# A change to a kernel

A Trainium2 kernel in raw Bass. Each change is traced through the code before it is run; then its result is given, and at the end why.

## The inputs

From the reference program:

~~~python
kernel_name = 'mk_adaln_d2_jaxref_r8_c3ef0d'
~~~

The reference program's inputs, by name, type and shape:

~~~text
L0_attn_x: float32 [8, 512, 128]
L0_attn_Wqkv: float32 [128, 384]
L0_attn_bqkv: float32 [384]
L0_attn_Wout: float32 [128, 128]
L0_attn_bout: float32 [128]
L0_ffn_w_gate: float32 [352, 128]
L0_ffn_w_up: float32 [352, 128]
L0_ffn_w_down: float32 [128, 352]
L0_c: float32 [8, 128]
L0_wmod: float32 [128, 768]
L1_attn_w_qkv: float32 [384, 128]
L1_attn_b_qkv: float32 [384]
L1_attn_w1_write: float32 [64, 128]
L1_attn_w2_write: float32 [64, 128]
L1_attn_w1_read: float32 [64, 128]
L1_attn_w2_read: float32 [64, 128]
L1_attn_w_out: float32 [128, 128]
L1_attn_b_out: float32 [128]
L1_attn_decay_logits: float32 [16]
L1_attn_bias_scale: float32 [16]
L1_ffn_w1_w: float32 [512, 128]
L1_ffn_w1_s: float32 [512]
L1_ffn_w2_w: float32 [512, 128]
L1_ffn_w2_s: float32 [512]
L1_ffn_h1_w: float32 [512, 512]
L1_ffn_h1_s: float32 [512]
L1_ffn_h2_w: float32 [512, 512]
L1_ffn_h2_s: float32 [512]
L1_ffn_w3_w: float32 [128, 512]
L1_ffn_w3_s: float32 [128]
L1_c: float32 [8, 128]
L1_wmod: float32 [128, 768]
~~~

## The kernel

This version passes the check below. Parts that the changes do not touch are left out, as marked.

~~~python
from contextlib import ExitStack
import concourse.bass as bass
import numpy as np
from concourse import mybir
F32 = mybir.dt.float32
F16 = mybir.dt.float16
BF16 = mybir.dt.bfloat16
I32 = mybir.dt.int32
ACT = mybir.ActivationFunctionType
ALU = mybir.AluOpType
AX = mybir.AxisListType
ds = bass.ds
P = 128
B, T, D = 8, 512, 128
NT = T // P
FF = 352
FB = FF // 16
HID = 512
NO = HID // P
H, DH = 16, 8
NL = 6
EPS = 1e-5
FP4_MAX = 6.0
BELOW_ONE = 1.0 - 2.0 ** -24
ROUND_HALF = 1.5 * 2.0 ** 22
PI = (0, 0, 0, 1, 1, 2)
PJ = (1, 2, 3, 2, 3, 3)
class Seq:
    def __init__(self, reg, s):
        self.reg, self.s = reg, s
    def __add__(self, n):
        return Seq(self.reg + n, self.s + n)
    def __sub__(self, n):
        return Seq(self.reg - n, self.s - n)
    def __mul__(self, n):
        return self.reg * n
class Count:
    def __init__(self, nc, ctx, name, turned=None, dma=False):
        self.sem, self.n, self.dma = ctx.enter_context(nc.semaphore(name)), 0, dma
        self.starts, self.ends = {}, {}
        if turned is not None:
            turned.append(self)
    def begin(self, b):
        self.s = b.s
        self.starts[b.s] = self.n
    def end(self):
        self.ends[self.s] = self.n
    def __call__(self, inst, n=1):
        inst.then_inc(self.sem, n)
        self.n += n
        return self, self.n
    def whole(self, b):
        return (self, self.ends[b.s]) if b.s in self.ends else None
    def part(self, b, k):
        return (self, self.starts[b.s] + k) if b.s in self.starts else None
    def zero(self):
        self.n = 0
        self.starts.clear()
        self.ends.clear()
def wait(eng, *marks):
    latest = {}
    for m in marks:
        if m is not None and m[1] > 0:
            latest[m[0]] = max(latest.get(m[0], 0), m[1])
    for c, n in latest.items():
        eng.wait_ge(c.sem, n)
def weave(main, side=(), every=1, steps=1):
    side = iter(side)
    for n, _ in enumerate(main):
        for _ in range((n + 1) * steps // every - n * steps // every):
            next(side, None)
    for _ in side:
        pass
def tiles(ap, n=NT):
    return ap.rearrange("p (t c) -> p t c", t=n)
def over(ap, n):
    return ap.rearrange("p (o c) -> p o c", o=1).to_broadcast([ap.shape[0], n, ap.shape[1]])
def each(ap, n):
    return ap.rearrange("p (c o) -> p c o", o=1).to_broadcast([ap.shape[0], ap.shape[1], n])
def build(nc, t, out, phases=4):
    pe, dve, act, pool, sp = nc.tensor, nc.vector, nc.scalar, nc.gpsimd, nc.sync
    ctx = ExitStack()
    with ctx:
        def sb(name, cols, dt=F32, rows=P, at=ctx):
            return at.enter_context(nc.sbuf_tensor(name, [rows, cols], dt))[:, :]
        bank = [ctx.enter_context(nc.psum_tensor(f"bank{i}", [P, 512], F32))[:, :] for i in range(8)]
        s_gate = ctx.enter_context(nc.semaphore("s_gate"))
        gates = [0]
        s_arrive = ctx.enter_context(nc.semaphore("s_arrive"))
        s_go = [(e, ctx.enter_context(nc.semaphore(f"s_go{i}"))) for i, e in enumerate((pe, dve, act, pool))]
        def turn(counts):
            for e, _ in s_go:
                e.drain().then_inc(s_arrive, 1)
            sp.wait_ge(s_arrive, len(s_go))
            for c in counts:
                if c.n and c.dma:
                    sp.wait_ge(c.sem, c.n)
            for c in counts:
                if c.n:
                    sp.sem_clear(c.sem)
                c.zero()
            sp.sem_clear(s_arrive)
            for e, go in s_go:
                sp.sem_inc(go, 1)
            for e, go in s_go:
                e.wait_ge(go, 1)
                e.sem_clear(go)
        def gate():
            gates[0] += 5
            for e in (pe, dve, act, pool, sp):
                e.drain().then_inc(s_gate, 1)
            for e in (pe, dve, act, pool, sp):
                e.wait_ge(s_gate, gates[0])
        X = sb("X", B * T)
        ident = sb("ident", P)
# ... lines 116 to 118 left out
        chan = {n: sb(n, B) for n in ("ca0", "sa0", "ca1", "sa1", "cb1", "sb1")}
        row = {n: sb(n, B * D) for n in ("ga1", "bg1", "gb1")}
# ... lines 121 to 125 left out
        with pre:
            LX = Count(nc, ctx, "LX")
            LW = Count(nc, ctx, "LW")
            G = Count(nc, ctx, "preG")
            V = Count(nc, ctx, "preV")
            A = Count(nc, ctx, "preA")
            M = Count(nc, ctx, "preM")
# ... lines 133 to 169 left out
            for l in range(2):
                for b in range(B):
                    k = 1 + (l * B + b) % 4
                    if (l * B + b) >= 4:
                        wait(pe, last[k])
                    mm = M(pe.matmul(bank[k], cs[l][:, b:b + 1].to_broadcast([P, P]), wmod[l][:, 2 * D:6 * D], start=True, stop=True))
                    wait(act, mm)
# ... lines 177 to 179 left out
            for l in range(2):
                mm = M(pe.matmul(bank[5][:, l * D:(l + 1) * D], bv[l].to_broadcast([P, P]), wo[l], start=True, stop=True))
            wait(dve, mm, last[k], last[1 + (k - 2) % 4], loaded)
            for l in range(2):
                v = V(dve.tensor_tensor(bvo[l], bank[5][:, l * D:(l + 1) * D], bout[l], ALU.add))
# ... lines 185 to 195 left out
            v = V(dve.tensor_tensor(tiles(row["gb1"], B), tiles(row["gb1"], B), over(w3s, B), ALU.mult))
            wait(sp, loaded, x_in)
            gate()
        def norm_steps(b, V, G, xh, free):
            Xb = X[:, ds(b * T, T)]
            for i in range(NT):
                v = V(dve.bn_stats(stats[:, i * 6:i * 6 + 6], Xb[:, i * D:(i + 1) * D]))
            yield
            wait(dve, v)
            for i in range(NT):
                v = V(dve.bn_aggr(mv[:, 2 * i:2 * i + 2], stats[:, i * 6:i * 6 + 6]))
            wait(dve, v)
            v = V(dve.tensor_scalar(ve, tiles(mv)[:, :, 1], EPS, None, ALU.add))
            wait(pool, v)
            g = G(pool.tensor_tensor(rstd, ve, neghalf[:, 0:NT], ALU.pow))
            yield
            yield
            wait(dve, g, *free)
            for i in range(NT):
                v = V(dve.tensor_scalar(xh[:, i * D:(i + 1) * D], Xb[:, i * D:(i + 1) * D], mv[:, 2 * i:2 * i + 1], rstd[:, i:i + 1], ALU.subtract, ALU.mult))
                if i % 2:
                    yield
            return v
        def norm_rows(*args):
            steps = norm_steps(*args)
            while True:
                try:
                    next(steps)
                except StopIteration as end:
                    return end.value
        def run_pairs(counts, first, body, last):
            first(Seq(0, 0))
            turn(counts)
            with nc.Fori(0, B // 2 - 1) as i:
                body(Seq(i * 2, 0))
                body(Seq(i * 2 + 1, 1))
                turn(counts)
            body(Seq(B - 2, 0))
            last(Seq(B - 1, 1))
        ph, turned = ExitStack(), []
        with ph:
            SCALE = float(D) ** -0.5
            VA, GA_, PA, AA = (Count(nc, ph, n, turned) for n in ("1VA", "1GA", "1PA", "1AA"))
            VB, GB_, PB, AB = (Count(nc, ph, n, turned) for n in ("1VB", "1GB", "1PB", "1AB"))
            LW = Count(nc, ph, "1LW")
# ... lines 241 to 246 left out
            E_ = [sb(f"E{i}", T, at=ph) for i in range(2)]
            PT = sb("PT", NT * T, at=ph)
# ... lines 249 to 255 left out
            gate()
            def stage_a(b):
                p = b.s % 2
                for c in (VA, GA_, PA, AA):
                    c.begin(b)
                v = norm_rows(b, VA, GA_, xh[p], [PA.whole(b - 2)])
                yield
                wait(pe, v, AA.whole(b - 1))
                for i in range(NT):
                    m = pe.transpose(psT[:, i * P:(i + 1) * P], xh[p][:, i * P:(i + 1) * P], ident)
                m = PA(m)
                yield
                wait(dve, m, PA.whole(b - 2))
                v = VA(dve.tensor_scalar(hT[p], psT, chan["ca0"][:, ds(b.reg, 1)], chan["sa0"][:, ds(b.reg, 1)], ALU.mult, ALU.add))
                yield
                wait(pe, v, VA.whole(b - 1), AA.whole(b - 1))
                mq = PA(pe.matmul(psQ, wqkv[:, 0:D], hT[p], start=True, stop=True))
                mk = PA(pe.matmul(psK, wqkv[:, D:2 * D], hT[p], start=True, stop=True))
                for i in range(NT):
                    m = pe.matmul(psT[:, i * P:(i + 1) * P], hT[p][:, i * P:(i + 1) * P], wqkv[:, 2 * D:3 * D], start=True, stop=True)
                    mv_ = PA(m)
                yield
                wait(dve, mq, PB.whole(b - 2))
                VA(dve.tensor_scalar(qT[p], psQ, bq[:, 0:1], SCALE, ALU.add, ALU.mult))
                wait(act, mk, PB.whole(b - 2))
                AA(act.activation(kT[p], psK, ACT.Identity, bias=bq[:, 1:2]))
                wait(act, mv_)
                AA(act.activation(v_[p], psT, ACT.Copy))
                for c in (VA, GA_, PA, AA):
                    c.end()
            def stage_b(b):
                p = b.s % 2
                for c in (VB, GB_, PB, AB):
# ... lines 289 to 296 left out
                def scores(a):
                    wait(pe, exp[a - 2] if a >= 2 else AB.whole(b - 1))
                    if a == 0:
                        wait(pe, VA.whole(b), AA.whole(b))
                    sm[a] = PB(pe.matmul(psS[a % 2], qT[p][:, a * P:(a + 1) * P], kT[p], start=True, stop=True))
                scores(0)
                for a in range(NT):
# ... lines 304 to 306 left out
                    if a == 0:
                        wait(dve, AB.whole(b - 1))
                    v = VB(dve.tensor_reduce(nm[:, a:a + 1], psS[a % 2], AX.X, ALU.max, negate=True))
                    wait(act, v)
# ... lines 311 to 343 left out
                yield
                wait(dve, m, rs, GB_.whole(b - 1))
                for a in range(NT):
                    v = VB(dve.scalar_tensor_tensor(Y[:, a * D:(a + 1) * D], psY[:, a * D:(a + 1) * D], rsum[:, a:a + 1], row["ga0"][:, ds(b * D, D)], ALU.mult, ALU.mult))
# ... lines 348 to 354 left out
            gate()
        def fp4(V, src, dst, n, tmps, free):
            amax, scale, inv, u, w = (x[:, 0:c] for x, c in zip(tmps, (n, n, n, n * 16, n * 16)))
            wait(dve, *free)
# ... lines 359 to 377 left out
        ph, turned = ExitStack(), []
        with ph:
            FP = 3 * P
            LW, VW, PW, AW = (Count(nc, ph, n) for n in ("2LW", "2VW", "2PW", "2AW"))
            VA, GA_, PA, AA = (Count(nc, ph, n, turned) for n in ("2VA", "2GA", "2PA", "2AA"))
            VB, GB_, PB, AB = (Count(nc, ph, n, turned) for n in ("2VB", "2GB", "2PB", "2AB"))
# ... lines 384 to 411 left out
            gate()
            def stage_a(b):
                p = b.s % 2
                for c in (VA, GA_, PA, AA):
                    c.begin(b)
                v = norm_rows(b, VA, GA_, xh[p], [PA.whole(b - 2)])
                yield
                wait(pool, v, VA.whole(b - 1))
                g = GA_(pool.tensor_tensor(tiles(hm), tiles(xh[p]), over(row["cb0"][:, ds(b * D, D)], NT), ALU.mult))
                yield
                wait(dve, g)
                v = VA(dve.tensor_tensor(tiles(hm), tiles(hm), over(row["sb0"][:, ds(b * D, D)], NT), ALU.add))
                wait(dve, v)
                v = fp4(VA, hm, xq, T // 16, tmps, [PA.whole(b - 1)])
                yield
                wait(pe, v, AA.whole(b - 1))
                for i in range(NT):
                    m = pe.transpose(psT[:, i * P:(i + 1) * P], xq[:, i * P:(i + 1) * P], ident)
                m = PA(m)
                wait(act, m, PA.whole(b - 2))
                a = AA(act.activation(xqT[p], psT, ACT.Copy))
                yield
                wait(pe, a, AA.whole(b - 1), VA.whole(b - 1))
                sil, prod = [], []
                for i in range(NT):
                    if i >= 2:
                        wait(pe, sil[i - 2], prod[i - 2])
                    mg = PA(pe.matmul(psG[i % 2][:, 0:FF], xqT[p][:, i * P:(i + 1) * P], wT["wg"][:, 0:FF], start=True, stop=True))
                    mu = PA(pe.matmul(psU[i % 2][:, 0:FF], xqT[p][:, i * P:(i + 1) * P], wT["wu"][:, 0:FF], start=True, stop=True))
                    wait(act, mg, prod[i - 2] if i >= 2 else VA.whole(b - 1))
                    sil.append(AA(act.activation(g_[i % 2], psG[i % 2][:, 0:FF], ACT.Silu)))
                    wait(dve, mu, sil[i], VB.whole(b - 2))
                    prod.append(VA(dve.tensor_tensor(h_[p][:, i * FP:i * FP + FF], psU[i % 2][:, 0:FF], g_[i % 2], ALU.mult)))
                    yield
                for c in (VA, GA_, PA, AA):
                    c.end()
            def stage_b(b):
                p = b.s % 2
                for c in (VB, GB_, PB, AB):
                    c.begin(b)
                Xb = X[:, ds(b * T, T)]
                ev, down = [], []
                for j in range(2):
                    v = fp4(VB, h_[p][:, j * 2 * FP:(j + 1) * 2 * FP], hq[:, j * 2 * FP:(j + 1) * 2 * FP], 2 * FP // 16, tmps, [VA.whole(b), PB.whole(b - 1)])
                    yield
                    for i in (2 * j, 2 * j + 1):
                        wait(pe, v, ev[i - 2] if i >= 2 else AB.whole(b - 1))
                        for k in range(3):
                            m = pe.transpose(psH[i % 2][:, k * P:(k + 1) * P], hq[:, i * FP + k * P:i * FP + (k + 1) * P], ident)
                        m = PB(m)
                        wait(act, m, down[i - 2] if i >= 2 else PB.whole(b - 1))
                        ev.append(AB(act.activation(hqT[i % 2], psH[i % 2][:, 0:FP], ACT.Copy)))
                        yield
                        wait(pe, ev[i])
                        if i == 0:
                            wait(pe, VB.whole(b - 1))
                        for k in range(3):
                            m = pe.matmul(psY[:, i * D:(i + 1) * D], hqT[i % 2][:, k * P:(k + 1) * P], wT["wd"][:, k * P:(k + 1) * P], start=k == 0, stop=k == 2)
                        down.append(PB(m))
                        yield
                wait(dve, down[3], GB_.whole(b - 1))
                v = VB(dve.tensor_tensor(tiles(Y), tiles(psY), over(row["gb0"][:, ds(b * D, D)], NT), ALU.mult))
                wait(pool, v)
                GB_(pool.tensor_tensor(Xb, Xb, Y, ALU.add))
                for c in (VB, GB_, PB, AB):
                    c.end()
# ... lines 478 to 483 left out
        ph, turned = ExitStack(), []
        with ph:
            SCALE = float(DH) ** -0.5
            HH, NR, KX = H // 2, NL * H, T * (NT - 1) // 2
            R1, R2 = 3 * DH, 3 * DH + 3 * NL
            LW, VW, GW, AW = (Count(nc, ph, n) for n in ("3LW", "3VW", "3GW", "3AW"))
            VA, GA_, PA, AA = (Count(nc, ph, n, turned) for n in ("3VA", "3GA", "3PA", "3AA"))
            VB, GB_, PB, AB = (Count(nc, ph, n, turned) for n in ("3VB", "3GB", "3PB", "3AB"))
            DW = Count(nc, ph, "3DW", turned, dma=True)
            DR = [Count(nc, ph, f"3DR{f}", turned, dma=True) for f in range(2)]
            scr = {n: nc.dram_tensor(f"scr_{n}", [2, k, r, w], F16, kind="Internal").ap()
# ... lines 495 to 502 left out
            VH = DH + 1
# ... lines 504 to 508 left out
            W = sb("W", H * P, at=ph)
            Dq, Dk = sb("Dq", T, rows=NR, at=ph), sb("Dk", KX, rows=NR, at=ph)
            QO = [sb(f"QO{f}", HH * T, F16, at=ph) for f in range(2)]
            KA = [sb(f"KA{f}", HH * KX, F16, at=ph) for f in range(2)]
            KB = [sb(f"KB{f}", HH * T, F16, at=ph) for f in range(2)]
            KC = [sb(f"KC{f}", HH * T, F16, at=ph) for f in range(2)]
            E_ = [sb(f"3E{i}", T, at=ph) for i in range(3)]
            PT = [sb(f"3PT{i}", NT * (NT + 1) // 2 * P, at=ph) for i in range(4)]
# ... lines 517 to 538 left out
            for a in range(1, NT):
                g = GW(pool.iota(Dk[:, off[a]:off[a + 1]], pattern=[[-1, P * a]], base=P * a, channel_multiplier=0, **flag))
            wait(act, ld)
            AW(act.activation(lg, lg, ACT.Sigmoid))
            a_ = AW(act.activation(lgc, lgc, ACT.Sigmoid))
# ... lines 544 to 562 left out
            gate()
            def stage_a(b, scored):
                p = b.s % 2
                for c in (VA, GA_, PA, AA, DW, *DR):
# ... lines 567 to 571 left out
                yield
                wait(pe, v, VA.whole(b - 1), AA.whole(b - 1))
                for i in range(NT):
                    m = pe.transpose(psA[:, i * P:(i + 1) * P], xh[:, i * P:(i + 1) * P], ident)
# ... lines 576 to 580 left out
                for j in range(2):
                    wait(pe, free)
                    m = PA(pe.matmul(psA, wqkv[:, j * D:(j + 1) * D], hT[:, 1:T + 1], start=True, stop=True))
                    yield
                    wait(dve, m, GA_.whole(b - 1))
                    free = VA(dve.tensor_scalar(x32[j], psA, bqk[:, j:j + 1], -SCALE if j == 0 else 1.0, ALU.add, ALU.mult))
                    yield
# ... lines 588 to 595 left out
                yield
                wait(act, m, scored.get((b.s - 2, "v")))
                free = AA(act.activation(vv[p][:, 0:NT * H * VH].rearrange("p (i h e) -> p i h e", i=NT, h=H)[:, :, :, 0:DH],
                                         psA.rearrange("p (i h e) -> p i h e", i=NT, h=H), ACT.Copy))
                vs = free
                mult = []
                for s in range(8):
# ... lines 603 to 608 left out
                    yield
                    wait(act, m, mult[s - 2] if s >= 2 else GA_.whole(b - 1))
                    free = AA(act.activation(cp[s % 2], psA[:, 0:4 * NR], ACT.Copy))
                    wait(pool, free)
                    mult.append(GA_(pool.tensor_tensor(M[:, s * 2 * NR:(s + 1) * 2 * NR], cp[s % 2][:, 0:2 * NR], cp[s % 2][:, 2 * NR:4 * NR], ALU.mult)))
                    if s == 1:
                        wait(sp, lo, vs, *(r.whole(b - 2) for r in DR))
                        DW(sp.dma_start(scr["std"][p].rearrange("k p t -> p k t"), rows_of(std, 4)), 16)
                        for r in range(1, NT):
# ... lines 618 to 634 left out
                for _ in range(3):
                    for out_, x_, y_ in ((nh, rn, rn), (nh, nh, n2)):
                        wait(pool, GA_(pool.tensor_tensor(out_, x_, y_, ALU.mult)))
                    wait(pool, GA_(pool.tensor_scalar(nh, nh, -0.5, 1.5, ALU.mult, ALU.add)))
                    g = GA_(pool.tensor_tensor(rn, rn, nh, ALU.mult))
                    wait(pool, g)
# ... lines 641 to 645 left out
                for j in range(2):
# ... lines 647 to 655 left out
                    yield
                    wait(dve, a, GA_.whole(b - 1))
                    if j == 0:
                        for r in range(1, NT):
# ... lines 660 to 670 left out
                def fetch(f, what):
                    by_head = lambda x, k: x[p][k].rearrange("(d h) t -> d h t", h=H)[:, f * HH:(f + 1) * HH, :]
                    for dst, n, r0, rows, kinds in what:
                        for k, kind in enumerate(kinds):
                            last = DR[f](sp.dma_start(dst[f][r0 + k * rows:r0 + (k + 1) * rows, :].rearrange("p (h t) -> p h t", h=HH), by_head(scr[n], kind)), 16)
                    return last
                for_qk = ((QO, "std", 0, DH, (0, 0, 1)), (KA, "kx", 0, DH, (0, 1, 0)), (KB, "std", 0, DH, (2, 3, 2)))
                for_lines = ((QO, "dq", R1, NL, (0, 0, 1)), (QO, "raw", R2, NL, (0, 0, 1)),
                             (KA, "dk", R1, NL, (0, 1, 0)), (KC, "raw", R2, NL, (2, 3, 2)))
                wait(sp, d, scored.get((b.s - 1, 0)))
                fetch(0, for_qk)
                wait(sp, g, free)
# ... lines 683 to 695 left out
            NU = len(units)
            blocks = [(a, k) for u in units for a in u for k in range(a + 1)]
            first_of = [sum(a + 1 for v in units[:x] for a in v) for x in range(NU)]
            def stage_b(bs, scored):
                exp, tr, ev, sc_, fin, inc, tw, av = ({} for _ in range(8))
                last = {}
                mark = last.get
                def at(g):
                    return bs[g // H], g % H
                def places(u):
                    return [(a, i * P) for i, a in enumerate(units[u % NU])]
                def width(u):
                    return sum(a + 1 for a in units[u % NU]) * P
                def scores(u):
                    b, h = at(u // NU)
                    f, hh = divmod(h, HH)
                    wait(pe, exp.get(u - 3))
                    if hh == 0 and u % NU == 0:
                        wait(pe, ready[b.s, f] if b.s else None)
                    ps = psS[u % 3]
                    for a, c in places(u):
# ... lines 717 to 725 left out
                def incidences(g):
                    b, h = at(g)
                    f, hh = divmod(h, HH)
                    wait(pe, mark("psI"))
                    if hh == 0:
                        wait(pe, ready[b.s, f] if b.s else None)
                    for a in range(NT):
                        c = hh * T + a * P
                        m = pe.matmul(psI[:, a * P:(a + 1) * P], QO[f][:, c:c + P], KC[f][:, c:c + P], start=True, stop=True)
                    inc[g] = PB(m)
                def weigh(g):
                    h = g % H
                    wait(dve, inc[g])
                    tw[g] = last["psI"] = VB(dve.tensor_tensor(tiles(tW[g % 2]), tiles(psI), over(W[:, h * P:(h + 1) * P], NT), ALU.mult))
                def softmax(u):
# ... lines 741 to 744 left out
                    for a, c in places(u):
                        if a:
                            wait(dve, fin.get(u - NU))
                            low[a] = VB(dve.tensor_reduce(mo[:, a:a + 1], ps[:, c:c + P * a], AX.X, ALU.min))
                    wait(dve, exp.get(u - 3))
                    for a, c in places(u):
                        wait(dve, low.get(a))
                        own = ps[:, c + P * a:c + P * (a + 1)]
                        n = NT * (u // NU % 2) + a
                        fin[u] = VB(dve.tensor_tensor_reduce(out=own, in0=own, in1=tW[g % 2][:, a * P:(a + 1) * P], scale=1.0,
                                                             scalar=mo[:, a:a + 1] if a else 1e30, op0=ALU.add, op1=ALU.min, accum_out=nm[:, n:n + 1]))
                    wait(act, fin[u], tr.get(u - 3))
                    for a, c in places(u):
                        n = NT * (u // NU % 2) + a
                        exp[u] = AB(act.activation(E_[u % 3][:, c:c + P * (a + 1)], ps[:, c:c + P * (a + 1)], ACT.Exp, bias=nm[:, n:n + 1], scale=-1.0))
                def turn_exp(u):
                    wait(pe, exp[u], ev.get(u - 2))
                    for c in range(0, width(u), P):
                        m = pe.transpose(psP[u % 2][:, c:c + P], E_[u % 3][:, c:c + P], ident)
                    tr[u] = PB(m)
                def keep_exp(u):
                    g, c = u // NU, first_of[u % NU] * P
                    wait(act, tr[u], av.get(g - 4))
                    ev[u] = AB(act.activation(PT[g % 4][:, c:c + width(u)], psP[u % 2][:, 0:width(u)], ACT.Copy))
                def values(g, k):
                    b = at(g)[0]
                    if k == 0:
                        wait(pe, ev[NU * (g + 1) + NU - 1], AA.whole(b), mark("psO") if g % 4 == 0 else None)
                    for a0, a1 in ((k, 2), (max(k, 2), NT)):
                        if a0 < a1:
                            n = blocks.index((a0, k))
                            step = 1 if a0 < 2 else 3
                            for x in (g, g + 1):
                                h = x % H
                                r, c = 32 * (h % 4), (k * H + h) * VH
                                m = pe.matmul(psO[r:r + 32, a0 * P:a1 * P], vv[b.s % 2][:, c:c + 32],
                                              tiles(PT[x % 4], len(blocks))[:, n:n + (a1 - a0 - 1) * step + 1:step, :],
                                              start=k == a0 == 0, stop=k == a1 - 1, skip_group_check=True)
                    if k == NT - 1:
                        av[g] = av[g + 1] = scored[b.s, "v"] = PB(m)
                def gather(g):
                    wait(act, av[g], mark("oS"))
                    last["psO"] = AB(act.activation(oS, psO, ACT.Copy))
                def turn_out(g):
                    wait(pe, mark("psO"), mark("psI"))
                    for i in range(NT):
                        m = pe.transpose(psI[:, i * P:(i + 1) * P], oS[:, i * P:(i + 1) * P], ident)
                    last["oS"] = PB(m)
                def normalise(g):
                    g4 = g % H // 4
                    pv = psI.rearrange("p (i j e) -> p i j e", i=NT, j=4)
                    rv = rs.rearrange("p (i j o) -> p i j o", i=NT, j=4)
                    wait(dve, mark("oS"))
                    v = VB(dve.reciprocal(rv, pv[:, :, :, DH:DH + 1]))
                    wait(dve, v, mark("O"))
                    last["psI"] = last["normed"] = VB(dve.tensor_tensor(O.rearrange("p (i j e) -> p i j e", i=NT, j=H)[:, :, 4 * g4:4 * g4 + 4, :],
                                                      pv[:, :, :, 0:DH], rv.to_broadcast([P, NT, 4, DH]), ALU.mult))
                def turn_rows(b):
                    wait(pe, mark("normed"), mark("psI"))
                    for i in range(NT):
                        m = pe.transpose(psI[:, i * P:(i + 1) * P], O[:, i * P:(i + 1) * P], ident)
                    last["O"] = PB(m)
                def keep_rows(b):
                    wait(act, mark("O"), mark("oT"))
                    last["psI"] = last["rows"] = AB(act.activation(oT, psI, ACT.Copy))
                def project(b):
                    wait(pe, mark("rows"), mark("psI"))
                    for i in range(NT):
                        m = pe.matmul(psI[:, i * D:(i + 1) * D], oT[:, i * P:(i + 1) * P], wo, start=True, stop=True)
                    last["oT"] = PB(m)
                def residual(b):
                    wait(dve, mark("oT"), mark("Y"))
                    last["psI"] = v = VB(dve.tensor_tensor(tiles(Y), tiles(psI), over(row["ga1"][:, ds(b * D, D)], NT), ALU.mult))
                    Xb = X[:, ds(b * T, T)]
                    wait(pool, v, biased[b.s])
                    last["Y"] = GB_(pool.tensor_tensor(Xb, Xb, Y, ALU.add))
                biased = {}
                def bias(b):
                    Xb = X[:, ds(b * T, T)]
                    wait(pool, VA.whole(b))
                    biased[b.s] = GB_(pool.tensor_tensor(tiles(Xb), tiles(Xb), over(row["bg1"][:, ds(b * D, D)], NT), ALU.add))
                then = {}
                after = lambda u, f, *args: then.setdefault(u, []).append((f, args))
                for g in range(1, H * len(bs), 2):
                    u = NU * g
                    for k, n in enumerate(PV):
                        after(u + n, values, g - 1, k)
                    if g % 4 == 3:
                        for n, f in ((7, gather), (8, turn_out), (9, normalise)):
                            after(u + n, f, g)
                    if g % H == H - 1:
                        for n, f in ((11, turn_rows), (12, keep_rows), (14, project), (15, residual)):
                            after(u + n, f, at(g)[0])
                total = NU * H * len(bs)
                scores(0)
                scores(1)
                incidences(0)
                weigh(0)
                for u in range(max(then) + 1):
                    g, x = divmod(u, NU)
                    if u % (NU * H) == 0 and u < total:
                        bias(at(g)[0])
                    if 0 < u <= total:
                        turn_exp(u - 1)
                    if u + 2 < total:
                        scores(u + 2)
                    more = u < total - NU
                    if x == 1 and more:
                        incidences(g + 1)
                    if u < total:
                        softmax(u)
                        if x == 2 and more:
                            weigh(g + 1)
                    yield
                    if 0 < u <= total:
                        keep_exp(u - 1)
                    for f, args in then.get(u, ()):
                        f(*args)
                    yield
            PV = (4, 5, 6, 6)
            def attend(bs, more):
                scored = {}
                for c in (VB, GB_, PB, AB):
                    c.begin(bs[0])
                side = (x for b in (bs if more else bs[:-1]) for x in stage_a(b + 1, scored))
                weave(stage_b(bs, scored), side, 3, 2)
                turn(turned)
            if phases >= 3:
                for _ in stage_a(Seq(0, 0), {}):
                    pass
                turn(turned)
                with nc.Fori(0, B // 2 - 1) as i:
                    attend([Seq(i * 2, 0), Seq(i * 2 + 1, 1)], True)
                attend([Seq(B - 2, 0), Seq(B - 1, 1)], False)
                gate()
        ph, turned = ExitStack(), []
        with ph:
            LW = Count(nc, ph, "4LW")
            VA, GA_, PA = (Count(nc, ph, n, turned) for n in ("4VA", "4GA", "4PA"))
            VB, GB_, PB, AB = (Count(nc, ph, n, turned) for n in ("4VB", "4GB", "4PB", "4AB"))
            w1, w2 = sb("ww1", HID, at=ph), sb("ww2", HID, at=ph)
            h1, h2 = sb("wh1", NO * HID, at=ph), sb("wh2", NO * HID, at=ph)
            w3 = sb("ww3", NO * D, at=ph)
            sc = {n: sb(n, NO, at=ph) for n in ("w1s", "w2s", "h1s", "h2s")}
            xh = [sb(f"4xh{i}", T, at=ph) for i in range(2)]
            hT = [sb(f"4hT{i}", T, at=ph) for i in range(2)]
            g_ = [sb(f"4g{i}", T, at=ph) for i in range(2)]
            A0, A1, A2 = (sb(f"act{i}", NO * T, at=ph) for i in range(3))
            Y = sb("4Y", T, at=ph)
            psT, psY, ps = bank[0], bank[1], bank[2:8]
            LW(sp.dma_start(w1, t["w1"]), 16)
            LW(sp.dma_start(w2, t["w2"]), 16)
            LW(act.dma_start(tiles(h1), t["h1"].rearrange("(k p) o -> p k o", p=P)), 16)
            LW(act.dma_start(tiles(h2), t["h2"].rearrange("(k p) o -> p k o", p=P)), 16)
            ld = LW(sp.dma_start(tiles(w3), t["w3"].rearrange("(k p) o -> p k o", p=P)), 16)
            for n in sc:
                ld = LW(sp.dma_start(sc[n], t[n]), 16)
            wait(sp, ld)
            gate()
            def stage_a(b):
                p = b.s % 2
                for c in (VA, GA_, PA):
                    c.begin(b)
                v = norm_rows(b, VA, GA_, xh[p], [PA.whole(b - 2)])
                yield
                wait(pe, v, VA.whole(b - 1))
                for i in range(NT):
                    m = pe.transpose(psT[:, i * P:(i + 1) * P], xh[p][:, i * P:(i + 1) * P], ident)
                m = PA(m)
                yield
                wait(dve, m, PB.whole(b - 2))
                VA(dve.tensor_scalar(hT[p], psT, chan["cb1"][:, ds(b.reg, 1)], chan["sb1"][:, ds(b.reg, 1)], ALU.mult, ALU.add))
                for c in (VA, GA_, PA):
                    c.end()
            def stage_b(b):
                p = b.s % 2
                for c in (VB, GB_, PB, AB):
                    c.begin(b)
                Xb = X[:, ds(b * T, T)]
                wait(pe, VA.whole(b), AB.whole(b - 1), VB.whole(b - 1))
                sil, prod = [], []
                for o in range(NO):
                    if o >= 3:
                        wait(pe, sil[o - 3], prod[o - 3])
                    m1 = PB(pe.matmul(ps[o % 3], w1[:, o * P:(o + 1) * P], hT[p], start=True, stop=True))
                    m2 = PB(pe.matmul(ps[3 + o % 3], w2[:, o * P:(o + 1) * P], hT[p], start=True, stop=True))
                    wait(act, m1, prod[o - 2] if o >= 2 else VB.whole(b - 1))
                    sil.append(AB(act.activation(g_[o % 2], ps[o % 3], ACT.Silu, scale=sc["w1s"][:, o:o + 1])))
                    wait(dve, m2, sil[o], PB.whole(b - 1))
                    prod.append(VB(dve.scalar_tensor_tensor(A0[:, o * T:(o + 1) * T], ps[3 + o % 3], sc["w2s"][:, o:o + 1], g_[o % 2], ALU.mult, ALU.mult)))
                    yield
                src, ready = A0, [prod[3]]
                n = 0
                done = [sil[2], sil[3]]
                for w, scale, dst in ((h1, "h1s", A1), (h2, "h2s", A2)):
                    gel = []
                    for o in range(NO):
                        if o == 0:
                            wait(pe, *ready, *done)
                        if n >= 6:
                            wait(pe, freed[n - 6])
                        for k in range(NO):
                            m = pe.matmul(ps[n % 6], w[:, k * HID + o * P:k * HID + (o + 1) * P], src[:, k * T:(k + 1) * T], start=k == 0, stop=k == NO - 1)
                        m = PB(m)
                        wait(act, m, PB.whole(b - 1))
                        gel.append(AB(act.activation(dst[:, o * T:(o + 1) * T], ps[n % 6], ACT.Gelu, scale=sc[scale][:, o:o + 1])))
                        if w is h1:
                            freed = gel
                        else:
                            freed = freed + gel[-1:]
                        n += 1
                        yield
                    src, ready, done = dst, [gel[-1]], []
                wait(pe, gel[-1])
                for a in range(NT):
                    for k in range(NO):
                        m = pe.matmul(psY[:, a * D:(a + 1) * D], A2[:, k * T + a * P:k * T + (a + 1) * P], w3[:, k * D:(k + 1) * D], start=k == 0, stop=k == NO - 1)
                m = PB(m)
                yield
                wait(dve, m, GB_.whole(b - 1))
                v = VB(dve.tensor_tensor(tiles(Y), tiles(psY), over(row["gb1"][:, ds(b * D, D)], NT), ALU.mult))
                wait(pool, v)
                GB_(pool.tensor_tensor(Xb, Xb, Y, ALU.add))
                for c in (VB, GB_, PB, AB):
                    c.end()
            if phases >= 4:
                run_pairs(turned, lambda b: weave(stage_a(b)),
                          lambda b: weave(stage_b(b), stage_a(b + 1)),
                          lambda b: weave(stage_b(b)))
                gate()
        S = Count(nc, ctx, "store")
        for b in range(B):
            s = S(sp.dma_start(out[b].rearrange("(t p) c -> p t c", p=P), tiles(X[:, b * T:(b + 1) * T])), 16)
        wait(sp, s)
_OUT = (B, T, D)
def kernel(**inputs):
    import concourse.bacc as bacc
    from concourse.bass_utils import run_bass_kernel_spmd
    g = {k: np.asarray(v) for k, v in inputs.items()}
    by_dim = lambda w: w.reshape(H, DH, D).transpose(1, 0, 2).reshape(D, D).T
    w = g["L1_attn_w_qkv"]
    qkv1 = np.concatenate([by_dim(w[0:D]), by_dim(w[D:2 * D]), w[2 * D:].T], 1)
    rI, rJ = (2, 3, 1, 0, 2, 0), (3, 1, 2, 3, 0, 1)
    pick = lambda w, idx: w.reshape(H, 4, D)[:, list(idx), :].transpose(1, 0, 2).reshape(NL * H, D).T
    lines = np.concatenate([pick(g["L1_attn_w1_write"], PI), pick(g["L1_attn_w1_write"], PJ),
                            pick(g["L1_attn_w2_write"], PJ), pick(g["L1_attn_w2_write"], PI),
                            pick(g["L1_attn_w1_read"], rI), pick(g["L1_attn_w1_read"], rJ),
                            pick(g["L1_attn_w2_read"], rJ), pick(g["L1_attn_w2_read"], rI)], 1)
    arrays = {
        "x": g["L0_attn_x"],
        "cT0": g["L0_c"].T, "cT1": g["L1_c"].T, "wmod0": g["L0_wmod"], "wmod1": g["L1_wmod"],
        "bout0": g["L0_attn_bout"], "bout1": g["L1_attn_b_out"],
        "bv0": g["L0_attn_bqkv"][2 * D:].reshape(D, 1), "bv1": g["L1_attn_b_qkv"][2 * D:].reshape(D, 1),
        "wo0": g["L0_attn_Wout"], "wo1": g["L1_attn_w_out"].T,
        "w3s": g["L1_ffn_w3_s"],
        "wg": g["L0_ffn_w_gate"], "wu": g["L0_ffn_w_up"], "wd": g["L0_ffn_w_down"],
        "w1": g["L1_ffn_w1_w"].T, "w2": g["L1_ffn_w2_w"].T, "h1": g["L1_ffn_h1_w"].T, "h2": g["L1_ffn_h2_w"].T, "w3": g["L1_ffn_w3_w"].T,
        "w1s": g["L1_ffn_w1_s"].reshape(NO, P).T, "w2s": g["L1_ffn_w2_s"].reshape(NO, P).T, "h1s": g["L1_ffn_h1_s"].reshape(NO, P).T, "h2s": g["L1_ffn_h2_s"].reshape(NO, P).T,
        "wqkv1": qkv1, "bqk1": np.stack([g["L1_attn_b_qkv"][j * D:(j + 1) * D].reshape(H, DH).T.reshape(D) for j in range(2)], 1),
        "wl": lines, "lg": g["L1_attn_decay_logits"], "bs": g["L1_attn_bias_scale"],
        "lgc": np.tile(g["L1_attn_decay_logits"], NL).reshape(-1, 1), "bsc": np.tile(g["L1_attn_bias_scale"], NL).reshape(-1, 1),
        "wqkv0": g["L0_attn_Wqkv"], "bqk0": g["L0_attn_bqkv"][:2 * D].reshape(2, D).T,
    }
    nc = bacc.Bacc("TRN2", target_bir_lowering=False, num_devices=1)
    arrays = {f"in_{k}": np.ascontiguousarray(v) for k, v in arrays.items()}
    t = {k[3:]: nc.dram_tensor(k, v.shape, mybir.dt.from_np(v.dtype), kind="ExternalInput").ap() for k, v in arrays.items()}
    out = nc.dram_tensor("out", _OUT, F32, kind="ExternalOutput").ap()
    build(nc, t, out)
    r = run_bass_kernel_spmd(nc, [arrays], core_ids=[0])
    return r.results[0]["out"]
~~~

## The check

Each version is built for the chip and then run in the instruction-level simulator with its race detector on. The run must end, and the outputs must be finite and agree with the reference within bounds. A version can fail by a data race, a semaphore race, a deadlock, NaN or inf, wrong values, a read of memory that it has not written, or a refusal by the build. The simulator fills memory that was never written with NaN and refuses most reads of bytes that still belong to an earlier tile. The race detector takes semaphore waits and drains, with what follows from them, as order. Queue order serves between TensorE's matmuls and transposes, except in the row-tile case below; on another engine it does not order a compute instruction's write after an earlier compute instruction's read, whatever the distance. It also counts as data races, when nothing orders them, two engines on one PSUM bank and 32-partition quadrant, reads included; two matmuls from different row tiles of one tiling mode into one bank and quadrant; and two Pool instructions in which different Q7 cores both read or both write the same 16 partitions, the cores being counted from each operand's start partition. A wait on an engine's compute instruction covers its earlier compute instructions. Most reads of SBUF or PSUM bytes last written under another tensor's name are refused, padding included.

## Change 1, to the kernel above

~~~diff
--- before.py
+++ after.py
@@ -879,103 +879,148 @@
                 gate()
         ph, turned = ExitStack(), []
         with ph:
-            LW = Count(nc, ph, "4LW")
-            VA, GA_, PA = (Count(nc, ph, n, turned) for n in ("4VA", "4GA", "4PA"))
+            LW, VW, AW = (Count(nc, ph, n) for n in ("4LW", "4VW", "4AW"))
+            VA, GA_, PA, AA = (Count(nc, ph, n, turned) for n in ("4VA", "4GA", "4PA", "4AA"))
             VB, GB_, PB, AB = (Count(nc, ph, n, turned) for n in ("4VB", "4GB", "4PB", "4AB"))
-            w1, w2 = sb("ww1", HID, at=ph), sb("ww2", HID, at=ph)
-            h1, h2 = sb("wh1", NO * HID, at=ph), sb("wh2", NO * HID, at=ph)
-            w3 = sb("ww3", NO * D, at=ph)
+            DO = Count(nc, ph, "4DO", turned, dma=True)
+            width = {"w1": HID, "w2": HID, "h1": NO * HID, "h2": NO * HID, "w3": NO * D}
+            wt = {n: [sb(f"{n}_{x}", c, F16, at=ph) for x in range(2)] for n, c in width.items()}
             sc = {n: sb(n, NO, at=ph) for n in ("w1s", "w2s", "h1s", "h2s")}
-            xh = [sb(f"4xh{i}", T, at=ph) for i in range(2)]
-            hT = [sb(f"4hT{i}", T, at=ph) for i in range(2)]
-            g_ = [sb(f"4g{i}", T, at=ph) for i in range(2)]
-            A0, A1, A2 = (sb(f"act{i}", NO * T, at=ph) for i in range(3))
+            xh = sb("4xh", T, at=ph)
+            h32 = [sb(f"h32{i}", T, at=ph) for i in range(2)]
+            hT = [[sb(f"4hT{i}{x}", T, F16, at=ph) for x in range(2)] for i in range(2)]
+            act_ = [[[sb(f"act{i}{l}{x}", NO * T, F16, at=ph) for x in range(2)] for l in range(2)] for i in range(2)]
+            g_ = [sb(f"4g{i}", T, at=ph) for i in range(3)]
+            f32_ = [sb(f"4f{i}", T, at=ph) for i in range(3)]
             Y = sb("4Y", T, at=ph)
             psT, psY, ps = bank[0], bank[1], bank[2:8]
-            LW(sp.dma_start(w1, t["w1"]), 16)
-            LW(sp.dma_start(w2, t["w2"]), 16)
-            LW(act.dma_start(tiles(h1), t["h1"].rearrange("(k p) o -> p k o", p=P)), 16)
-            LW(act.dma_start(tiles(h2), t["h2"].rearrange("(k p) o -> p k o", p=P)), 16)
-            ld = LW(sp.dma_start(tiles(w3), t["w3"].rearrange("(k p) o -> p k o", p=P)), 16)
-            for n in sc:
-                ld = LW(sp.dma_start(sc[n], t[n]), 16)
-            wait(sp, ld)
-            gate()
-            def stage_a(b):
+            stage = ExitStack()
+            with stage:
+                w32 = {n: sb(f"{n}_32", c, at=stage) for n, c in width.items()}
+                got = {}
+                for n in ("w1", "w2"):
+                    got[n] = LW(sp.dma_start(w32[n], t[n]), 16)
+                for n in sc:
+                    LW(sp.dma_start(sc[n], t[n]), 16)
+                for n in ("h1", "h2", "w3"):
+                    got[n] = LW(sp.dma_start(tiles(w32[n]), t[n].rearrange("(k p) o -> p k o", p=P)), 16)
+                for n in ("w1", "w2", "h1", "h2", "w3"):
+                    wait(act, got["w3"])
+                    a = AW(act.activation(wt[n][0], w32[n], ACT.Copy))
+                    wait(dve, a)
+                    v = VW(dve.tensor_tensor(wt[n][1], w32[n], wt[n][0], ALU.subtract))
+                gate()
+            def stage_a(b, used):
                 p = b.s % 2
-                for c in (VA, GA_, PA):
+                for c in (VA, GA_, PA, AA):
                     c.begin(b)
-                v = norm_rows(b, VA, GA_, xh[p], [PA.whole(b - 2)])
-                yield
+                if b.s >= 2:
+                    while p not in used:
+                        yield
+                v = yield from norm_steps(b, VA, GA_, xh, [PA.whole(b - 1)])
                 wait(pe, v, VA.whole(b - 1))
                 for i in range(NT):
-                    m = pe.transpose(psT[:, i * P:(i + 1) * P], xh[p][:, i * P:(i + 1) * P], ident)
+                    m = pe.transpose(psT[:, i * P:(i + 1) * P], xh[:, i * P:(i + 1) * P], ident)
                 m = PA(m)
                 yield
-                wait(dve, m, PB.whole(b - 2))
-                VA(dve.tensor_scalar(hT[p], psT, chan["cb1"][:, ds(b.reg, 1)], chan["sb1"][:, ds(b.reg, 1)], ALU.mult, ALU.add))
-                for c in (VA, GA_, PA):
+                wait(dve, m)
+                v = VA(dve.tensor_scalar(h32[p], psT, chan["cb1"][:, ds(b.reg, 1)], chan["sb1"][:, ds(b.reg, 1)], ALU.mult, ALU.add))
+                yield
+                wait(act, v, used.get(p))
+                a = AA(act.activation(hT[p][0], h32[p], ACT.Copy))
+                yield
+                wait(dve, a)
+                VA(dve.tensor_tensor(hT[p][1], h32[p], hT[p][0], ALU.subtract))
+                for c in (VA, GA_, PA, AA):
                     c.end()
-            def stage_b(b):
-                p = b.s % 2
-                for c in (VB, GB_, PB, AB):
-                    c.begin(b)
-                Xb = X[:, ds(b * T, T)]
-                wait(pe, VA.whole(b), AB.whole(b - 1), VB.whole(b - 1))
-                sil, prod = [], []
-                for o in range(NO):
-                    if o >= 3:
-                        wait(pe, sil[o - 3], prod[o - 3])
-                    m1 = PB(pe.matmul(ps[o % 3], w1[:, o * P:(o + 1) * P], hT[p], start=True, stop=True))
-                    m2 = PB(pe.matmul(ps[3 + o % 3], w2[:, o * P:(o + 1) * P], hT[p], start=True, stop=True))
-                    wait(act, m1, prod[o - 2] if o >= 2 else VB.whole(b - 1))
-                    sil.append(AB(act.activation(g_[o % 2], ps[o % 3], ACT.Silu, scale=sc["w1s"][:, o:o + 1])))
-                    wait(dve, m2, sil[o], PB.whole(b - 1))
-                    prod.append(VB(dve.scalar_tensor_tensor(A0[:, o * T:(o + 1) * T], ps[3 + o % 3], sc["w2s"][:, o:o + 1], g_[o % 2], ALU.mult, ALU.mult)))
-                    yield
-                src, ready = A0, [prod[3]]
-                n = 0
-                done = [sil[2], sil[3]]
-                for w, scale, dst in ((h1, "h1s", A1), (h2, "h2s", A2)):
-                    gel = []
+            def stage_b(bs, used):
+                last = {}
+                mark = last.get
+                ready = {}
+                n_ps, n_f = [0], [0]
+                def passes(out, pairs, then=True):
+                    todo = [(l[x], r[y]) for l, r in pairs for x, y in ((0, 0), (1, 0), (0, 1))]
+                    for n, (l, r) in enumerate(todo):
+                        m = pe.matmul(out, l, r, start=n == 0, stop=n == len(todo) - 1)
+                    return m
+                def split(make, eng, hi, lo, buf):
+                    f = n_f[0] % len(f32_)
+                    n_f[0] += 1
+                    wait(eng, mark(("f", f)))
+                    v = make(f32_[f])
+                    wait(act, v, mark(buf))
+                    a = AB(act.activation(hi, f32_[f], ACT.Copy))
+                    wait(dve, a, v)
+                    last["f", f] = VB(dve.tensor_tensor(lo, f32_[f], hi, ALU.subtract))
+                    return last["f", f]
+                def column(w, k, o, n=HID):
+                    return [x[:, k * n + o * P:k * n + (o + 1) * P] for x in w]
+                def rows(x, k, at=0, n=T):
+                    return [y[:, k * T + at:k * T + at + n] for y in x]
+                for s, b in enumerate(bs):
                     for o in range(NO):
-                        if o == 0:
-                            wait(pe, *ready, *done)
-                        if n >= 6:
-                            wait(pe, freed[n - 6])
-                        for k in range(NO):
-                            m = pe.matmul(ps[n % 6], w[:, k * HID + o * P:k * HID + (o + 1) * P], src[:, k * T:(k + 1) * T], start=k == 0, stop=k == NO - 1)
-                        m = PB(m)
-                        wait(act, m, PB.whole(b - 1))
-                        gel.append(AB(act.activation(dst[:, o * T:(o + 1) * T], ps[n % 6], ACT.Gelu, scale=sc[scale][:, o:o + 1])))
-                        if w is h1:
-                            freed = gel
-                        else:
-                            freed = freed + gel[-1:]
-                        n += 1
+                        q1, q2 = n_ps[0] % 6, (n_ps[0] + 1) % 6
+                        n_ps[0] += 2
+                        wait(pe, mark(q1), AA.whole(b), VA.whole(b))
+                        m1 = PB(passes(ps[q1], [(column(wt["w1"], 0, o), hT[s])]))
+                        wait(pe, mark(q2))
+                        m2 = used[s] = PB(passes(ps[q2], [(column(wt["w2"], 0, o), hT[s])]))
+                        i = (s * NO + o) % 3
+                        wait(act, m1, mark(("g", i)))
+                        last[q1] = AB(act.activation(g_[i], ps[q1], ACT.Silu, scale=sc["w1s"][:, o:o + 1]))
+                        def gated(out):
+                            wait(dve, m2, last[q1])
+                            last[q2] = last["g", i] = VB(dve.scalar_tensor_tensor(out, ps[q2], sc["w2s"][:, o:o + 1], g_[i], ALU.mult, ALU.mult))
+                            return last[q2]
+                        ready[s, 0] = split(gated, dve, *(x[:, o * T:(o + 1) * T] for x in act_[s][0]), ("act", s, 0))
                         yield
-                    src, ready, done = dst, [gel[-1]], []
-                wait(pe, gel[-1])
-                for a in range(NT):
-                    for k in range(NO):
-                        m = pe.matmul(psY[:, a * D:(a + 1) * D], A2[:, k * T + a * P:k * T + (a + 1) * P], w3[:, k * D:(k + 1) * D], start=k == 0, stop=k == NO - 1)
-                m = PB(m)
-                yield
-                wait(dve, m, GB_.whole(b - 1))
-                v = VB(dve.tensor_tensor(tiles(Y), tiles(psY), over(row["gb1"][:, ds(b * D, D)], NT), ALU.mult))
-                wait(pool, v)
-                GB_(pool.tensor_tensor(Xb, Xb, Y, ALU.add))
-                for c in (VB, GB_, PB, AB):
-                    c.end()
+                for l, (w, scale) in enumerate((("h1", "h1s"), ("h2", "h2s"))):
+                    src, dst = l, 1 - l
+                    for s, b in enumerate(bs):
+                        for o in range(NO):
+                            q = n_ps[0] % 6
+                            n_ps[0] += 1
+                            wait(pe, mark(q), ready[s, src])
+                            m = last["act", s, src] = PB(passes(ps[q], [(column(wt[w], k, o), rows(act_[s][src], k)) for k in range(NO)]))
+                            def gelu(out):
+                                wait(act, m)
+                                last[q] = AB(act.activation(out, ps[q], ACT.Gelu, scale=sc[scale][:, o:o + 1]))
+                                return last[q]
+                            new = split(gelu, act, *(x[:, o * T:(o + 1) * T] for x in act_[s][dst]), ("act", s, dst))
+                            yield
+                        ready[s, dst] = new
+                for s, b in enumerate(bs):
+                    wait(pe, ready[s, 0], mark("Y"))
+                    for a in range(NT):
+                        m = passes(psY[:, a * D:(a + 1) * D], [(rows(act_[s][0], k, a * P, P), [x[:, k * D:(k + 1) * D] for x in wt["w3"]]) for k in range(NO)])
+                    m = PB(m)
+                    yield
+                    wait(dve, m, mark("X"))
+                    last["Y"] = VB(dve.tensor_tensor(tiles(Y), tiles(psY), over(row["gb1"][:, ds(b * D, D)], NT), ALU.mult))
+                    Xb = X[:, ds(b * T, T)]
+                    wait(pool, last["Y"])
+                    last["X"] = GB_(pool.tensor_tensor(Xb, Xb, Y, ALU.add))
+                    wait(sp, last["X"])
+                    DO(sp.dma_start(out[ds(b.reg, 1)].rearrange("o (t p) c -> p (o t) c", p=P), tiles(Xb)), 16)
+                    yield
+            def feed(bs, more):
+                used = {}
+                side = (x for b in (bs if more else ()) for x in stage_a(b + 2, used))
+                weave(stage_b(bs, used), side)
+                turn(turned)
             if phases >= 4:
-                run_pairs(turned, lambda b: weave(stage_a(b)),
-                          lambda b: weave(stage_b(b), stage_a(b + 1)),
-                          lambda b: weave(stage_b(b)))
-                gate()
-        S = Count(nc, ctx, "store")
-        for b in range(B):
-            s = S(sp.dma_start(out[b].rearrange("(t p) c -> p t c", p=P), tiles(X[:, b * T:(b + 1) * T])), 16)
-        wait(sp, s)
+                for b in range(2):
+                    for _ in stage_a(Seq(b, b), {}):
+                        pass
+                turn(turned)
+                with nc.Fori(0, B // 2 - 1) as i:
+                    feed([Seq(i * 2, 0), Seq(i * 2 + 1, 1)], True)
+                feed([Seq(B - 2, 0), Seq(B - 1, 1)], False)
+            else:
+                S = Count(nc, ph, "store")
+                for b in range(B):
+                    x = S(sp.dma_start(out[b].rearrange("(t p) c -> p t c", p=P), tiles(X[:, b * T:(b + 1) * T])), 16)
+                wait(sp, x)
 _OUT = (B, T, D)
 def kernel(**inputs):
     import concourse.bacc as bacc
~~~

### Trace

1. Hunks in order.
- Counts: adds `4VW`, `4AW`, `4AA` and a DMA count `4DO`; `AA` and `DO` are turned.
- Buffers: fp16 pairs `wt`, `hT[p][x]`, `act_[s][l][x]`; fp32 `h32` (2), `g_` (3), `f32_` (3), single `xh`, `Y`; temporary `w32`.
- Weight load: nine DMAs on `LW`, a hi copy on ScalarE, a lo subtract on VectorE, then `gate()`.
- `stage_a(b, used)`: waits for a `used` key, yields through the norm, transposes into bank 0, writes `h32`, then splits to `hT`.
- `stage_b(bs, used)`: two batches per turn, banks 2..7 rotated by `n_ps`, three-pass matmuls, `split` through `f32_`, `psY` in bank 1, per-batch DMA to `out`.
- Driver: `feed` replaces `run_pairs`; the final `gate()` and the store loop go, the store loop surviving only for phases < 4.

2. Space. `wt`: 5632 columns × 2 B × 2 = 22 KiB. `act_`: 8 × 4 KiB = 32. `w32`: 22. `xh` 2, `h32` 4, `hT` 4, `g_` 6, `f32_` 6, `Y` 2. The sum is 100 KiB. Phase 3's printed `QO`, `KA`, `KB`, `KC`, `PT`, `E_`, `W` already take 16+24+16+16+20+6+8 = 106 KiB beside the same globals and fit, so this fits.

3. Weight load. `LW` reaches 16×9 = 144, and `got["w3"]` is the last, so its mark is 144. `wait(act, got["w3"])` is a wait for the full sum, which no partial mixture of DMAs can meet. `wt[n][0]` is written on ScalarE, `wait(dve, a)` precedes the subtract that reads it, and `gate()` drains all engines before any matmul. `sc` is covered by the same 144. `w32` is released after the gate and nothing is allocated over it. Are the shapes right? `tiles(w32["h1"])` is [128,4,512] and `w3` is [128,4,128]; both match the rearranged sources.

4. Driver and registers. The prologue runs batches 0 and 1 with s = 0, 1, then `turn`. The loop runs i = 0..2 with pairs (0,1), (2,3), (4,5), preparing b+2, which covers 2..7. The last feed is (6,7) with no side work. Every batch is prepared and consumed once. Side batches have s = 2, 3, so `AA.whole(b)` and `VA.whole(b)` in `stage_b` are None; `turn` drained PE, VectorE, ScalarE and Pool, so `hT` from the preceding turn is ordered. Counts are zeroed at each turn, so every loop trip starts from the values assumed by the trace.

5. `used`. It is set at every o: `m2 = used[s] = PB(...)`. Could `stage_a` pick up the mark of o=0 and overwrite `hT[0]` while o=1..3 still read it? One side step follows each main step:
- main 1 (s0,o0), side: bn_stats;
- main 2, side: bn_aggr, pow;
- main 3, side: the empty yield;
- main 4 (s0,o3), side: xh 0,1;
- main 5 (s1,o0), side: xh 2,3;
- main 6, side: transposes;
- main 7, side: `h32`;
- main 8 (s1,o3), side: `wait(act, v, used.get(p))` and the hi copy.
By side step 8, `used[0]` is the mark of (s0,o3). The lo write waits on the hi copy and inherits that order. Side step 9 finishes s=2 and starts s=3; `used[1]` has been final since main step 8. The suspicion closes by four steps of margin for p=0 and more for p=1. The `while p not in used` loop cannot spin for ever, because the key exists before the first side step for p=0.

6. Single `xh` and shared norm buffers. `free` is `PA.whole(b - 1)`: for s=3 it is the transposes of s=2, ended before s=3 begins, and for s=2 `turn` does the work. `stats` is rewritten only after VectorE waited for the bn_aggr instructions. `mv` and `rstd` are read by the xh writes; those are waited by PE, whose transpose is waited by `wait(dve, m)`, so the next bn_aggr and the next Pool pow follow. `ve` is rewritten after VectorE waited for the pow. `psT` is rewritten after `VA.whole(b - 1)`, which covers the `h32` read of bank 0. `h32[p]` is written once per turn.

7. PSUM rotation. The gated part uses n_ps 0..15: o=0 banks slots 0,1; o=1 slots 2,3; o=2 slots 4,5; o=3 slots 0,1 with `mark(0)` the first Silu and `mark(1)` the first gated product. The h1 part starts at 16 % 6 = 4, with waits on the last reader of slot 4. Each slot has a single reader, recorded in `last[q]`, and PE waits for it before the next `start`. No two engines meet in a bank.

8. `g_` and `f32_`. `g_[i]` is rewritten after `mark(("g", i))`, the product that read it. For `f32_[f]`, the writer (VectorE or ScalarE) waits on the lo subtract three uses back, and that subtract waited for the ScalarE hi copy, so both readers are covered. The own-engine reads are waited too: `wait(act, v, mark(buf))` and `wait(dve, a, v)`. The Trainium skill warns that a same-engine read after write needs a semaphore; these are present.

9. `act_`. l=0 reads `act_[s][0]` and writes `act_[s][1]`; l=1 reads 1 and writes 0. Could the l=1 writes hit bytes the h1 matmuls still read? `buf` is ("act", s, 0), whose mark is the h1 matmul of o=3 for that s. Closed on ScalarE, and on VectorE through `a`. PE waits `ready[s, src]`, the last lo subtract, which covers earlier subtracts and, through `a`, all hi copies. `w3` reads `act_[s][0]` after `ready[s, 0]`, reset by `ready[s, dst] = new`.

10. Matmul operands. hi·hi, lo·hi, hi·lo, all fp16 SBUF into fp32 PSUM, 128×128 stationary and at most 512 columns. `start` is at n=0 only, `stop` at the last of 3 or 12. In `psY` the four column groups run one after another, so a later start clears bits of finished groups only, keeping their data, as the Trainium skill's PSUM page says. Dropping lo·lo leaves an error near 2^-22, harmless while values stay below fp16's range. Weights and scaled activations look moderate, though the input ranges are not printed.

11. Tail. `psY` for s=1 waits `mark("Y")`; `Y` waits `mark("X")`. The Pool add waits for `Y`, `wait(sp, last["X"])` precedes the store. `X[b]` is not touched again; side reads use b+2 and b+3. `DO` reaches 32, and `turn` waits for 32 before clearing, so two DMAs on one semaphore have no intermediate wait. The last `turn` also holds SP until batches 6 and 7 have landed, which replaces the removed `wait(sp, s)`.

12. Store shape. `out[ds(b.reg,1)]` is [1,512,128]; `o` has size 1 and merges with t, giving [128,4,128], equal to `tiles(Xb)`. Inside `stage_b`, `out` is the outer argument: only `passes`, `gated` and `gelu` take their own `out`. The register offsets on both sides of an SP DMA are new in the printed code; partitions still come from dim 0. Maximum b is 7, so no bound is passed.

13. Order of waits. Each mark belongs to an instruction emitted earlier, so no cycle arises. `gated` and `gelu` are called at once, so their captured `q1`, `q2`, `m` and `i` are current. Keys such as `("f", f)` match `last["f", f]`.

14. Weighing. No fault was found. The riskiest new access is the ScalarE write of `hT[p][0]` during the same turn as its readers; `wait(act, v, used.get(p))` at side step 8 closes it, because the key already holds o=3. Residual doubt lies in the register-addressed store and in fp16 range. The forecast is a pass.

Verdict before the run: it passes the check (chance of passing: 88 in 100).

### Result

The version passed the check.

## Why change 1 passed

A near version failed with a semaphore race:

~~~text
SemaphoreRace: DVE (I-8507) waits for semaphore $149 4VW >= 3, which can be met by Activation (I-8505) (incremented it to 2), Activation (I-8509) (incremented it to 3) and also by Activation (I-8505) (incremented it to 2), DVE (I-8503) (incremented it to 6): on hardware the wait may pass after either.
~~~

From that version to this one:

~~~diff
--- before.py
+++ after.py
@@ -880,5 +880,5 @@
         ph, turned = ExitStack(), []
         with ph:
-            LW, VW = Count(nc, ph, "4LW"), Count(nc, ph, "4VW")
+            LW, VW, AW = (Count(nc, ph, n) for n in ("4LW", "4VW", "4AW"))
             VA, GA_, PA, AA = (Count(nc, ph, n, turned) for n in ("4VA", "4GA", "4PA", "4AA"))
             VB, GB_, PB, AB = (Count(nc, ph, n, turned) for n in ("4VB", "4GB", "4PB", "4AB"))
@@ -907,5 +907,5 @@
                 for n in ("w1", "w2", "h1", "h2", "w3"):
                     wait(act, got["w3"])
-                    a = VW(act.activation(wt[n][0], w32[n], ACT.Copy))
+                    a = AW(act.activation(wt[n][0], w32[n], ACT.Copy))
                     wait(dve, a)
                     v = VW(dve.tensor_tensor(wt[n][1], w32[n], wt[n][0], ALU.subtract))
~~~

The place that could break most easily is the weight load. ScalarE runs the five hi copies behind `wait(act, got["w3"])` alone and never waits for a VectorE subtract, so it may be several copies ahead. What keeps it right is `a = AW(act.activation(wt[n][0], w32[n], ACT.Copy))`. `4AW` is raised only by ScalarE, so `wait(dve, a)` asks for 1 to 5 and each value names one copy. `4VW` is raised only by VectorE.

The near version put both on `4VW`. In program order the w1 copy is 1, the w1 subtract 2 and the w2 copy 3. The message says DVE's wait for `4VW >= 3` can be met with Activation I-8505 and I-8509, or with I-8505 and DVE I-8503. Likely I-8505 is the w2 copy, I-8509 the h1 copy and I-8503 the w1 subtract. A third copy can then stand in for the subtract. The deciding rule is that an increment which a wait did not count, and which is large enough to stand in for one it counted, must be ordered after the wait or after the increments it counted; the third copy is ordered after neither the wait nor the w1 subtract.

By count, two of those three increments must still be copies, so the w2 data would probably be there; that is not run on a chip.

The trace in hindsight. The forecast was right. Step 3 came nearest to the deciding place: "`wait(dve, a)` precedes the subtract that reads it". It showed data order but never asked which engines raise the semaphore behind `a`, the one thing the near version got wrong, though step 1 had listed `4VW` and `4AW` as separate counts. Step 5's `used` timing recounts correctly: the mark is final at main step 4 and read at side step 8.

Step 2 leaned on globals partly left out, and step 10 on input ranges not printed. The pass settles both step 14 doubts for the simulator: the register-addressed store and the fp16 range on the tested inputs.

To carry over. When a change adds a load-time split in which one engine copies ahead and another subtracts, check that each count they wait on is raised by one engine's compute instructions only, or that every increment a wait did not count is ordered after that wait or after the increments it counted, as well as that the data order holds.
